# A change to a kernel

A Trainium2 kernel in Tile. Each change is traced through the code before it is run; then its result is given, and at the end why.

## The inputs

The reference program's inputs, by name, type and shape:

~~~text
L0_attn_x: float32 [16, 256, 256]
L0_attn_W_q: float32 [256, 256]
L0_attn_W_kv: float32 [256, 256]
L0_attn_W_o: float32 [256, 256]
L0_ffn_select_weight: float32 [8, 256, 8]
L0_ffn_select_mean_diff: float32 [8, 256]
L0_ffn_imp_center: float32 [8]
L0_ffn_imp_slope: float32 [8]
L0_ffn_lora_update: float32 [8, 256, 8]
L0_ffn_lora_degen: float32 [8, 256, 8]
L0_ffn_bias_w: float32 [8, 256]
L0_ffn_debias_w: float32 [8, 256]
L1_attn_W_qkv: float32 [768, 256]
L1_attn_W_o: float32 [256, 256]
L1_ffn_W_fc: float32 [1024, 256]
L1_ffn_W_proj: float32 [256, 1024]
~~~

## The kernel

This version passes the check below.

~~~python
from contextlib import ExitStack
import numpy as np
import concourse.bass as bass
import concourse.tile as tile
from concourse import mybir
from concourse.bass import ds, ts
from concourse._compat import with_exitstack
F32 = mybir.dt.float32
BF16 = mybir.dt.bfloat16
AF = mybir.ActivationFunctionType
ALU = mybir.AluOpType
AX = mybir.AxisListType
PSUM = bass.MemoryType.PSUM
P = 128
D = 256
S = 256
NB = 16
GB = 4
NG = NB // GB
H = 16
HD = 16
NE = 8
NR = 8
HID = 1024
GROUP = 64
NJ = 3 * D // HD
ZQ = H * S
VW = 18
LN_EPS = 1e-5
RMS_EPS = float(np.finfo(np.float32).eps)
TINY = 1e-8
C_ID, C_TRI, C_ONE, C_REV, C_MASK, C_FT, C_INV = 0, 128, 384, 386, 394, 530, 1042
C_ALL = C_INV + 3 * 2 * P
def constants():
    c = np.zeros((P, C_ALL), np.float64)
    c[:, C_ID : C_ID + P] = np.eye(P)
    c[:, C_TRI : C_TRI + S] = np.arange(S)[None, :] >= np.arange(P)[:, None]
    c[16::32, C_ONE] = 1.0
    c[:, C_REV : C_REV + NE] = NE - np.arange(NE)
    for n in range(NE):
        c[n, C_MASK + n * NR : C_MASK + (n + 1) * NR] = -1.0
        c[n, C_MASK + 64 + n * NR : C_MASK + 64 + (n + 1) * NR] = -1.0
        c[n, C_MASK + 128 + n] = 1.0
    n = np.arange(HD)
    f = np.zeros((HD, 2, 8))
    inv = np.zeros((3, HD, 8))
    for k in range(8):
        co, si = np.cos(2 * np.pi * k * n / HD), np.sin(2 * np.pi * k * n / HD)
        alt = (-1.0) ** n
        f[:, 0, k] = co / np.sqrt(16 if k == 0 else 8)
        f[:, 1, k] = alt / 4 if k == 0 else -si / np.sqrt(8)
        inv[0, :, k] = co / 16
        inv[1, :, k] = alt / 16 if k == 0 else -co / 16
        inv[2, :, k] = 0 if k == 0 else -si / 16
    ft = np.zeros((H, HD, 2, H, 8))
    iv = np.zeros((3, H, HD, H, 8))
    for h in range(H):
        ft[h, :, :, h, :] = f
        iv[:, h, :, h, :] = inv
    ft = ft.reshape(2, P, 2 * P)
    iv = iv.reshape(3, 2, P, P)
    for e in range(2):
        c[:, C_FT + e * 256 : C_FT + (e + 1) * 256] = ft[e]
        for m in range(3):
            at = C_INV + (m * 2 + e) * P
            c[:, at : at + P] = iv[m, e]
    return c.astype(np.float32)
@with_exitstack
def forward(ctx, tc, x, wq, wkv, wo0T, f0, degen, cs, wqkvT, wo1T, wfc, wproj, cst, out):
    nc = tc.nc
    V, A, G, T = nc.vector, nc.scalar, nc.gpsimd, nc.tensor
    const = ctx.enter_context(tc.tile_pool(name="const", bufs=1))
    ps_mm = ctx.enter_context(tc.tile_pool(name="ps_mm", bufs=3, space=PSUM))
    ps_sc = ctx.enter_context(tc.tile_pool(name="ps_sc", bufs=4, space=PSUM))
    ps_av = ctx.enter_context(tc.tile_pool(name="ps_av", bufs=1, space=PSUM))
    def bank(shape):
        return ps_mm.tile(shape, F32, tag="mm", name="mm")
    small = const.tile([P, C_FT], F32, name="small")
    nc.sync.dma_start(small, cst[:, 0:C_FT])
    ident = small[:, C_ID : C_ID + P]
    tri = small[:, C_TRI : C_TRI + S]
    onerow = small[:, C_ONE : C_ONE + 1]
    rev = small[:, C_REV : C_REV + NE]
    ones = const.tile([P, P], F32, name="ones")
    V.memset(ones, 1.0)
    mhalf = const.tile([P, 2 * 2 * H], F32, name="mhalf")
    V.memset(mhalf, -0.5)
    wf = const.tile([P, 2, 2, 2, P], F32, name="wf")
    gi = const.tile([P, 3, D], F32, name="gi")
    r0 = const.tile([P, 2, 136], F32, name="r0")
    r0b = const.tile([P, 136], F32, name="r0b")
    dg = const.tile([72, D], F32, name="dg")
    slope = const.tile([P, NE], F32, name="slope")
    center = const.tile([P, NE], F32, name="center")
    wp = const.tile([P, 2, NJ, 32], F32, name="wp")
    wo1 = const.tile([P, 2, D], F32, name="wo1")
    w1T = const.tile([P, 2, HID], F32, name="w1T")
    w2T = const.tile([P, HID // P, D], F32, name="w2T")
    xp = ctx.enter_context(tc.tile_pool(name="xp", bufs=2))
    def load_x(b):
        xt = xp.tile([P, 2, D], F32, tag="x", name="x")
        nc.sync.dma_start(xt, x[b].rearrange("(t p) d -> p t d", p=P))
        return xt
    loaded = {}
    with tc.tile_pool(name="setup", bufs=1) as sp:
        fi = sp.tile([P, C_ALL - C_FT], F32, name="fi")
        nc.sync.dma_start(fi, cst[:, C_FT:C_ALL])
        wqs = sp.tile([P, 2, 2, D], F32, name="wqs")
        nc.sync.dma_start(wqs[:, 0], wq.rearrange("(c p) d -> p c d", p=P))
        nc.sync.dma_start(wqs[:, 1], wkv.rearrange("(c p) d -> p c d", p=P))
        wos = sp.tile([P, 2, D], F32, name="wos")
        nc.sync.dma_start(wos, wo0T.rearrange("(c p) e -> p c e", p=P))
        loaded[0], loaded[1] = load_x(0), load_x(1)
        f0s = sp.tile([P, 2, 144], F32, name="f0s")
        nc.sync.dma_start(f0s, f0.rearrange("(c p) f -> p c f", p=P))
        nc.sync.dma_start(dg, degen)
        nc.sync.dma_start(center, cs[0:1, :].partition_broadcast(P))
        nc.sync.dma_start(slope, cs[1:2, :].partition_broadcast(P))
        wqr = sp.tile([P, 2, 3 * D], F32, name="wqr")
        nc.sync.dma_start(wqr, wqkvT.rearrange("(c p) e -> p c e", p=P))
        nc.sync.dma_start(wo1, wo1T.rearrange("(c p) e -> p c e", p=P))
        for s in range(2):
            for dc in range(2):
                ps = bank([P, 2, P])
                for e in range(2):
                    T.matmul(
                        ps.rearrange("p a f -> p (a f)"),
                        wqs[:, s, e, ts(dc, P)],
                        fi[:, ts(e, 256)],
                        start=(e == 0),
                        stop=(e == 1),
                    )
                V.tensor_copy(wf[:, dc, :, s, :], ps)
        for m in range(3):
            ps = bank([P, D])
            for e in range(2):
                at = C_INV - C_FT + (m * 2 + e) * P
                T.matmul(ps, fi[:, at : at + P], wos[:, e, :], start=(e == 0), stop=(e == 1))
            V.tensor_copy(gi[:, m, :], ps)
        V.tensor_copy(r0[:, :, 0:128], f0s[:, :, 0:128])
        V.tensor_scalar(r0[:, :, 128:136], f0s[:, :, 128:136], -2.0, None, ALU.mult)
        ps = bank([NE, 136])
        for lo, hi, by in ((0, 64, 128), (128, 136, 128), (64, 128, 136)):
            for c in range(2):
                T.matmul(
                    ps[:, lo:hi], f0s[:, c, by : by + NE], f0s[:, c, lo:hi],
                    start=(c == 0), stop=(c == 1),
                )
        rows = sp.tile([NE, 136], F32, name="rows")
        V.tensor_tensor(rows, ps, small[0:NE, C_MASK : C_MASK + 136], ALU.mult)
        ps = bank([P, 136])
        T.matmul(ps, ones[0:NE, :], rows, start=True, stop=True)
        V.tensor_copy(r0b, ps)
        G.memset(wp, 0.0)
        for c in range(2):
            G.tensor_copy(wp[:, c, :, 0:HD], wqr[:, c, :].rearrange("p (j d) -> p j d", d=HD))
        def ternary(w_dram, pool_tag, n_rows, n_cols):
            rc, gc = n_rows // P, n_cols // GROUP
            ng = rc * gc
            w = sp.tile([P, rc, n_cols], F32, tag="tw", name="tw")
            nc.sync.dma_start(w, w_dram.rearrange("(c p) f -> p c f", p=P))
            wg = w.rearrange("p c (g k) -> p (c g) k", k=GROUP)
            wb = sp.tile([P, ng, GROUP], BF16, tag="twb", name="twb")
            V.tensor_copy(wb, wg)
            tot = sp.tile([P, ng], F32, tag="ttot", name="ttot")
            V.tensor_reduce(tot, wb, AX.X, ALU.add, apply_absolute_value=True)
            sb = sp.tile([P, ng], BF16, tag="tsb", name="tsb")
            V.tensor_scalar(sb, tot, 1.0 / GROUP, None, ALU.mult)
            tiny = sp.tile([P, 1], BF16, tag="tiny", name="tiny")
            V.memset(tiny, TINY)
            sc = sp.tile([P, ng], F32, tag="tsc", name="tsc")
            V.tensor_tensor(sc, sb, tiny.to_broadcast([P, ng]), ALU.max)
            th = sp.tile([P, 2, ng], F32, tag="tth", name="tth")
            V.tensor_scalar(th[:, 0], sc, 257.0 / 512.0, None, ALU.mult)
            V.tensor_scalar(th[:, 1], sc, -257.0 / 512.0, None, ALU.mult)
            def wide(a):
                return a.unsqueeze(2).to_broadcast([P, ng, GROUP])
            up = sp.tile([P, ng, GROUP], F32, tag="tup", name="tup")
            dn = sp.tile([P, ng, GROUP], F32, tag="tdn", name="tdn")
            V.tensor_tensor(up, wb, wide(th[:, 0]), ALU.is_gt)
            V.tensor_tensor(dn, wb, wide(th[:, 1]), ALU.is_lt)
            G.tensor_tensor(up, up, dn, ALU.subtract)
            V.tensor_tensor(up, up, wide(sc), ALU.mult)
            G.tensor_tensor(up, up, wg, ALU.subtract)
            G.tensor_tensor(up, up, wg, ALU.add)
            return up.rearrange("p (c g) k -> p c (g k)", c=rc)
        t1 = ternary(wfc, "fc", HID, D)
        for kc in range(2):
            for q in range(2):
                ps = bank([P, 4, P])
                for i in range(4):
                    T.transpose(ps[:, i, :], t1[:, q * 4 + i, ts(kc, P)], ident)
                A.copy(w1T[:, kc, ts(q, 512)], ps.rearrange("p i f -> p (i f)"))
        t2 = ternary(wproj, "proj", D, HID)
        for q in range(4):
            ps = bank([P, 2, 2, P])
            for i in range(2):
                for c in range(2):
                    T.transpose(ps[:, i, c, :], t2[:, c, ts(q * 2 + i, P)], ident)
            A.copy(
                w2T[:, q * 2 : q * 2 + 2, :].rearrange("p i f -> p (i f)"),
                ps.rearrange("p i c f -> p (i c f)"),
            )
    wk = ctx.enter_context(tc.tile_pool(name="wk", bufs=2))
    one = ctx.enter_context(tc.tile_pool(name="one", bufs=1))
    st = ctx.enter_context(tc.tile_pool(name="st", bufs=4))
    def transposed(src, tag, bufs):
        ps = bank([P, 2, S])
        for t in range(2):
            for c in range(2):
                T.transpose(ps[:, c, ts(t, P)], src[:, t, ts(c, P)], ident)
        xT = wk.tile([P, 2, S], F32, tag=tag, name=tag, bufs=bufs)
        A.copy(xT, ps)
        return xT
    def rsqrt(dst, src, scale, eps, n):
        G.tensor_scalar(dst, src, scale, eps, ALU.mult, ALU.add)
        G.tensor_tensor(dst, dst, mhalf[:, 0:n], ALU.pow)
    def layernorm(y, dst):
        sta = st.tile([P, 2, 6], F32, tag="sta", name="sta")
        mv = st.tile([P, 2, 2], F32, tag="mv", name="mv")
        for t in range(2):
            V.bn_stats(sta[:, t, :], y[:, t, :])
            V.bn_aggr(mv[:, t, :], sta[:, t, :])
        rs = st.tile([P, 2], F32, tag="rs", name="rs")
        rsqrt(rs, mv[:, :, 1], 1.0, LN_EPS, 2)
        for t in range(2):
            V.tensor_scalar(
                dst[:, t, :], y[:, t, :], mv[:, t, 0:1], rs[:, t : t + 1], ALU.subtract, ALU.mult
            )
    x2s, x2Ts, x3s = {}, {}, {}
    def front(b):
        xt = loaded.pop(b) if b in loaded else load_x(b)
        xT = transposed(xt, "xT", 2)
        yield
        pq = []
        ss = st.tile([P, 2, 2 * H], F32, tag="ss", name="ss")
        for t in range(2):
            ps = bank([P, 2, 2 * H, 8])
            for c in range(2):
                T.matmul(
                    ps.rearrange("p a s k -> p (a s k)"),
                    xT[:, c, ts(t, P)],
                    wf[:, c].rearrange("p a s f -> p (a s f)"),
                    start=(c == 0),
                    stop=(c == 1),
                )
            sq = wk.tile([P, 2, 2 * H, 8], F32, tag="sq", name="sq", bufs=1)
            A.activation(sq, ps, AF.Square)
            V.tensor_reduce(ss[:, t, :], sq.rearrange("p a s k -> p s a k"), AX.XY, ALU.add)
            pq.append(ps)
        rn = st.tile([P, 2, 2 * H], F32, tag="rn", name="rn")
        G.tensor_tensor(
            rn.rearrange("p t s -> p (t s)"),
            ss.rearrange("p t s -> p (t s)"),
            mhalf,
            ALU.pow,
        )
        qk = []
        for t in range(2):
            n = wk.tile([P, 2, 2 * H, 8], F32, tag="qk", name="qk")
            V.tensor_tensor(
                n, pq[t], rn[:, t, :].unsqueeze(1).unsqueeze(3).to_broadcast([P, 2, 2 * H, 8]), ALU.mult
            )
            qk.append(n.rearrange("p a (s h) k -> p a s (h k)", s=2))
        yield
        ps = bank([P, 2, S])
        for a in range(2):
            for t in range(2):
                T.transpose(ps[:, a, ts(t, P)], qk[t][:, a, 0, :], ident)
        qT = wk.tile([P, 2, S], F32, tag="qT", name="qT", bufs=1)
        A.copy(qT, ps)
        cu = bank([P, 2, S])
        for a in range(2):
            T.matmul(cu[:, a, :], qk[0][:, a, 1, :], tri, start=True, stop=False)
            T.matmul(cu[:, a, P:S], qk[1][:, a, 1, :], tri[:, 0:P], start=False, stop=True)
        pd = wk.tile([P, 3, S], F32, tag="pd", name="pd", bufs=1)
        cr = wk.tile([P, S], F32, tag="cr", name="cr", bufs=1)
        V.tensor_tensor(pd[:, 0:2, :], qT, cu, ALU.mult)
        V.tensor_tensor(pd[:, 2, :], qT[:, 0, :], cu[:, 1, :], ALU.mult)
        V.tensor_tensor(cr, qT[:, 1, :], cu[:, 0, :], ALU.mult)
        G.tensor_tensor(pd[:, 2, :], pd[:, 2, :], cr, ALU.add)
        yield
        ps = bank([P, 2, D])
        for t in range(2):
            for m in range(3):
                T.matmul(ps[:, t, :], pd[:, m, ts(t, P)], gi[:, m, :], start=(m == 0), stop=(m == 2))
        y = wk.tile([P, 2, D], F32, tag="y", name="y")
        V.tensor_tensor(y, ps, xt, ALU.add)
        x1 = wk.tile([P, 2, D], F32, tag="x1", name="x1", bufs=1)
        layernorm(y, x1)
        yield
        xT = transposed(x1, "xT", 2)
        x1sq = st.tile([P, 2], F32, tag="x1sq", name="x1sq")
        for t in range(2):
            sq = wk.tile([P, D], F32, tag="sq1", name="sq1", bufs=1)
            A.activation(sq, x1[:, t, :], AF.Square, accum_out=x1sq[:, t : t + 1])
        ps = bank([P, 2, 136])
        for t in range(2):
            for c in range(2):
                T.matmul(ps[:, t, :], xT[:, c, ts(t, P)], r0[:, c, :], start=(c == 0), stop=(c == 1))
        f = wk.tile([P, 2, 136], F32, tag="f", name="f", bufs=1)
        V.tensor_tensor(f, ps, r0b.unsqueeze(1).to_broadcast([P, 2, 136]), ALU.add)
        yield
        c2 = wk.tile([P, 2, 64], F32, tag="c2", name="c2", bufs=1)
        G.tensor_tensor(c2, f[:, :, 0:64], f[:, :, 0:64], ALU.mult)
        def e16(name):
            return st.tile([P, 2, NE], F32, tag=name, name=name, bufs=2)
        def per_token(a):
            return a.unsqueeze(2).to_broadcast([P, 2, NE])
        def per_expert(a):
            return a.unsqueeze(1).to_broadcast([P, 2, NE])
        num = e16("num")
        V.tensor_reduce(num, c2.rearrange("p t (n s) -> p t n s", s=NR), AX.X, ALU.add)
        z = e16("z")
        V.tensor_tensor(z, f[:, :, 128:136], per_token(x1sq), ALU.add)
        V.reciprocal(z, z)
        V.tensor_tensor(z, num, z, ALU.mult)
        V.tensor_tensor(z, z, per_expert(center), ALU.subtract)
        V.tensor_tensor(z, z, per_expert(slope), ALU.mult)
        gate = e16("gate")
        A.activation(gate, z, AF.Exp, scale=-1.0)
        V.tensor_scalar(gate, gate, 1.0, None, ALU.add)
        V.reciprocal(gate, gate)
        top = st.tile([P, 2], F32, tag="top", name="top", bufs=2)
        V.tensor_reduce(top, gate, AX.X, ALU.max)
        oh = e16("oh")
        V.tensor_tensor(oh, gate, per_token(top), ALU.is_equal)
        V.tensor_tensor(oh, oh, per_expert(rev), ALU.mult)
        first = st.tile([P, 2], F32, tag="first", name="first", bufs=2)
        V.tensor_reduce(first, oh, AX.X, ALU.max)
        V.tensor_tensor(oh, oh, per_token(first), ALU.is_equal)
        keep = st.tile([P, 2], F32, tag="keep", name="keep", bufs=2)
        V.tensor_scalar(keep, top, -1.0, 2.0, ALU.mult, ALU.add)
        mk = wk.tile([P, 2, 72], F32, tag="mk", name="mk", bufs=1)
        V.tensor_tensor(mk[:, :, 64:72], oh, per_token(top), ALU.mult)
        for t in range(2):
            V.tensor_tensor(
                mk[:, t, 0:64].rearrange("p (n r) -> p n r", r=NR),
                f[:, t, 64:128].rearrange("p (n r) -> p n r", r=NR),
                mk[:, t, 64:72].unsqueeze(2).to_broadcast([P, NE, NR]),
                ALU.mult,
            )
        yield
        ps = bank([72, 2, P])
        for t in range(2):
            T.transpose(ps[:, t, :], mk[:, t, :], ident)
        mT = wk.tile([72, 2, P], F32, tag="mT", name="mT", bufs=1)
        A.copy(mT, ps)
        ps = bank([P, 2, D])
        for t in range(2):
            T.matmul(ps[:, t, :], mT[:, t, :], dg, start=True, stop=True)
        y = wk.tile([P, 2, D], F32, tag="y", name="y")
        for t in range(2):
            V.scalar_tensor_tensor(
                y[:, t, :], x1[:, t, :], keep[:, t : t + 1], ps[:, t, :], ALU.mult, ALU.add
            )
        x2 = wk.tile([P, 2, D], F32, tag="x2", name="x2", bufs=2 * GB)
        layernorm(y, x2)
        x2s[b] = x2
        yield
        x2Ts[b] = transposed(x2, "x2T", GB)
        yield
    def attention(i):
        zt = one.tile([P, NJ * S], F32, tag="zt", name="zt")
        ztv = zt.rearrange("p (l j) -> p j l", j=NJ)
        for jp in range(NJ // 2):
            ps = ps_sc.tile([P, 2, S], F32, tag="sc", name="sc")
            for jj in range(2):
                for c in range(2):
                    for g in range(GB):
                        T.matmul(
                            ps[32 * g : 32 * g + 32, jj, :],
                            wp[:, c, jp * 2 + jj, :],
                            x2Ts[i * GB + g][:, c, :],
                            start=(c == 0),
                            stop=(c == 1),
                        )
            dst = ztv[:, jp * 2 : jp * 2 + 2, :]
            if jp % 2:
                V.tensor_scalar(dst, ps, onerow, None, ALU.add)
            else:
                A.activation(dst, ps, AF.Identity, bias=onerow)
            if jp % 2:
                yield
        def part(g, rows, which, h, at=0, n=S):
            lo = which * ZQ + h * S + at
            return zt[32 * g : 32 * g + rows, lo : lo + n]
        nm = one.tile([P, GB, H, 2], F32, tag="nm", name="nm")
        for h in range(H):
            sc = [ps_sc.tile([P, 2, S], F32, tag="sc", name="sc") for _ in range(GB)]
            for t in range(2):
                for g in range(GB):
                    T.matmul(
                        sc[g][:, t, :], part(g, HD, 0, h, t * P, P), part(g, HD, 1, h),
                        start=True, stop=True,
                    )
            for g in range(GB):
                V.tensor_reduce(nm[:, g, h, :], sc[g], AX.X, ALU.max, negate=True)
            yield
        ps = bank([P, P])
        T.transpose(ps, nm.rearrange("p g h t -> p (g h t)"), ident)
        nmT = one.tile([P, P], F32, tag="nmT", name="nmT")
        A.copy(nmT, ps)
        for g in range(GB):
            nc.sync.dma_start(
                zt[32 * g + HD : 32 * g + HD + 1, 0:ZQ].rearrange("o (c q) -> o c q", q=P),
                nmT[32 * g : 32 * g + 32, :],
            )
        v = one.tile([P, GB, H, 2, VW], F32, tag="v", name="v")
        for g in range(GB):
            for half in range(2):
                ps = bank([P, 8, 2, VW])
                for h in range(8):
                    for c in range(2):
                        T.transpose(
                            ps[:, h, c, :],
                            part(g, VW, 2, half * 8 + h, c * P, P),
                            ident[32 * g : 32 * g + VW, 32 * g : 32 * g + VW],
                        )
                A.copy(v[:, g, ts(half, 8)], ps)
            yield
        o = one.tile([P, 2 * GB, D], F32, tag="o", name="o")
        def weights(h):
            sc = [ps_sc.tile([P, 2, S], F32, tag="sc", name="sc") for _ in range(GB)]
            for c in range(2):
                for g in range(GB):
                    T.matmul(
                        sc[g][:, c, :], part(g, HD + 1, 1, h, c * P, P), part(g, HD + 1, 0, h),
                        start=True, stop=True,
                    )
            es = []
            for g in range(GB):
                e = wk.tile([P, 2, S], F32, tag="es", name="es", bufs=6)
                A.activation(e, sc[g], AF.Exp, scale=HD ** -0.5)
                es.append(e)
            return es
        def values(h, es):
            av = ps_av.tile([P, 2 * GB, VW], F32, tag="av", name="av")
            for g in range(GB):
                for t in range(2):
                    for c in range(2):
                        T.matmul(
                            av[:, g * 2 + t, :], es[g][:, c, ts(t, P)], v[:, g, h, c, :],
                            start=(c == 0), stop=(c == 1),
                        )
            rc = st.tile([P, 2 * GB, 1], F32, tag="rc", name="rc")
            V.reciprocal(rc, av[:, :, HD : HD + 1])
            V.tensor_tensor(
                o[:, :, ts(h, HD)], av[:, :, 0:HD], rc.to_broadcast([P, 2 * GB, HD]), ALU.mult
            )
        for h in range(H):
            values(h, weights(h))
            yield
        for g in range(GB):
            b = i * GB + g
            oT = transposed(o[:, 2 * g : 2 * g + 2, :], "xT", 2)
            ps = bank([P, 2, D])
            for t in range(2):
                for c in range(2):
                    T.matmul(ps[:, t, :], oT[:, c, ts(t, P)], wo1[:, c, :], start=(c == 0), stop=(c == 1))
            y = wk.tile([P, 2, D], F32, tag="y", name="y")
            V.tensor_tensor(y, ps, x2s.pop(b), ALU.add)
            x3 = wk.tile([P, 2, D], F32, tag="x3", name="x3", bufs=GB)
            layernorm(y, x3)
            x3s[b] = x3
            yield
    def back(b):
        x3 = x3s.pop(b)
        xT = transposed(x3, "xT", 2)
        yield
        h = wk.tile([P, HID // P, S], F32, tag="h", name="h", bufs=1)
        acc = wk.tile([P, 2, S], F32, tag="acc", name="acc", bufs=1)
        for q in range(HID // P // 2):
            ps = bank([P, 2, S])
            for i in range(2):
                for c in range(2):
                    T.matmul(
                        ps[:, i, :], w1T[:, c, ts(q * 2 + i, P)], xT[:, c, :], start=(c == 0), stop=(c == 1)
                    )
            r = wk.tile([P, 2, S], F32, tag="r", name="r")
            A.activation(r, ps, AF.Relu)
            hq = h[:, q * 2 : q * 2 + 2, :]
            V.tensor_tensor(hq, r, r, ALU.mult)
            if q == 0:
                G.tensor_tensor(acc, hq, hq, ALU.mult)
            else:
                h2 = wk.tile([P, 2, S], F32, tag="h2", name="h2", bufs=1)
                G.tensor_tensor(h2, hq, hq, ALU.mult)
                G.tensor_tensor(acc, acc, h2, ALU.add)
            yield
        ps = bank([P, 2, D])
        for t in range(2):
            for k in range(HID // P):
                T.matmul(
                    ps[:, t, :], h[:, k, ts(t, P)], w2T[:, k, :], start=(k == 0), stop=(k == HID // P - 1)
                )
        pm = bank([P, 2])
        for t in range(2):
            for i in range(2):
                T.matmul(pm[:, t : t + 1], acc[:, i, ts(t, P)], ones[:, 0:1], start=(i == 0), stop=(i == 1))
        ms = st.tile([P, 2], F32, tag="ms", name="ms")
        V.tensor_copy(ms, pm)
        rs = st.tile([P, 2], F32, tag="rr", name="rr")
        rsqrt(rs, ms, 1.0 / HID, RMS_EPS, 2)
        y = wk.tile([P, 2, D], F32, tag="y", name="y")
        for t in range(2):
            V.scalar_tensor_tensor(
                y[:, t, :], ps[:, t, :], rs[:, t : t + 1], x3[:, t, :], ALU.mult, ALU.add
            )
        yo = wk.tile([P, 2, D], F32, tag="yo", name="yo", bufs=1)
        layernorm(y, yo)
        nc.sync.dma_start(out[b].rearrange("(t p) d -> p t d", p=P), yo)
        yield
    def together(a, b):
        live = [a, b]
        while live:
            live = [s for s in live if next(s, live) is not live]
    def rest(i):
        if i > 0:
            for g in range(GB):
                yield from back((i - 1) * GB + g)
        if i + 1 < NG:
            for g in range(GB):
                yield from front((i + 1) * GB + g)
    for g in range(GB):
        for _ in front(g):
            pass
    for i in range(NG):
        together(attention(i), rest(i))
    for g in range(GB):
        for _ in back((NG - 1) * GB + g):
            pass
def kernel(**inputs):
    import concourse.bacc as bacc
    from concourse.bass_utils import run_bass_kernel_spmd
    a = {k: np.asarray(v) for k, v in inputs.items()}
    dn = lambda w: np.transpose(w, (1, 0, 2)).reshape(D, NE * NR)
    arrays = {
        "x": a["L0_attn_x"],
        "wq": a["L0_attn_W_q"],
        "wkv": a["L0_attn_W_kv"],
        "wo0T": a["L0_attn_W_o"].T,
        "f0": np.concatenate(
            [
                dn(a["L0_ffn_select_weight"]),
                dn(a["L0_ffn_lora_update"]),
                a["L0_ffn_select_mean_diff"].T,
                a["L0_ffn_debias_w"].T,
            ],
            axis=1,
        ),
        "degen": np.concatenate(
            [np.transpose(a["L0_ffn_lora_degen"], (0, 2, 1)).reshape(NE * NR, D), a["L0_ffn_bias_w"]], axis=0
        ),
        "cs": np.stack([a["L0_ffn_imp_center"], a["L0_ffn_imp_slope"]]),
        "wqkvT": a["L1_attn_W_qkv"].T,
        "wo1T": a["L1_attn_W_o"].T,
        "wfc": a["L1_ffn_W_fc"],
        "wproj": a["L1_ffn_W_proj"],
        "cst": constants(),
    }
    arrays = {f"in_{k}": np.ascontiguousarray(v) for k, v in arrays.items()}
    nc = bacc.Bacc("TRN2", target_bir_lowering=False, num_devices=1)
    args = [
        nc.dram_tensor(k, v.shape, mybir.dt.from_np(v.dtype), kind="ExternalInput").ap() for k, v in arrays.items()
    ]
    o = nc.dram_tensor("out_0", (NB, S, D), F32, kind="ExternalOutput").ap()
    with tile.TileContext(nc) as tc:
        forward(tc, *args, o)
    r = run_bass_kernel_spmd(nc, [arrays], core_ids=[0])
    return r.results[0]["out_0"]
~~~

## The check

Each version is built for the chip and then run in the instruction-level simulator with its race detector on. The run must end, and the outputs must be finite and agree with the reference within bounds. A version can fail by a data race, a semaphore race, a deadlock, NaN or inf, wrong values, a read of memory that it has not written, or a refusal by the build. The simulator fills memory that was never written with NaN and refuses most reads of bytes that still belong to an earlier tile. Tile gives a tile its slot at its first write; tiles of one tag take their slots in the order in which the code first writes them, while other ready work may be reordered; a deadlock over slots is found when the kernel is built.

## Change 1, to the kernel above

~~~diff
--- before.py
+++ after.py
@@ -3,7 +3,7 @@
 import concourse.bass as bass
 import concourse.tile as tile
 from concourse import mybir
-from concourse.bass import ds, ts
+from concourse.bass import ts
 from concourse._compat import with_exitstack
 F32 = mybir.dt.float32
 BF16 = mybir.dt.bfloat16
@@ -24,18 +24,18 @@
 HID = 1024
 GROUP = 64
 NJ = 3 * D // HD
+JT = 8
 ZQ = H * S
 VW = 18
 LN_EPS = 1e-5
 RMS_EPS = float(np.finfo(np.float32).eps)
 TINY = 1e-8
-C_ID, C_TRI, C_ONE, C_REV, C_MASK, C_FT, C_INV = 0, 128, 384, 386, 394, 530, 1042
+C_ID, C_TRI, C_REV, C_MASK, C_FT, C_INV = 0, 128, 384, 392, 528, 1040
 C_ALL = C_INV + 3 * 2 * P
 def constants():
     c = np.zeros((P, C_ALL), np.float64)
     c[:, C_ID : C_ID + P] = np.eye(P)
     c[:, C_TRI : C_TRI + S] = np.arange(S)[None, :] >= np.arange(P)[:, None]
-    c[16::32, C_ONE] = 1.0
     c[:, C_REV : C_REV + NE] = NE - np.arange(NE)
     for n in range(NE):
         c[n, C_MASK + n * NR : C_MASK + (n + 1) * NR] = -1.0
@@ -79,7 +79,6 @@
     nc.sync.dma_start(small, cst[:, 0:C_FT])
     ident = small[:, C_ID : C_ID + P]
     tri = small[:, C_TRI : C_TRI + S]
-    onerow = small[:, C_ONE : C_ONE + 1]
     rev = small[:, C_REV : C_REV + NE]
     ones = const.tile([P, P], F32, name="ones")
     V.memset(ones, 1.0)
@@ -92,10 +91,16 @@
     dg = const.tile([72, D], F32, name="dg")
     slope = const.tile([P, NE], F32, name="slope")
     center = const.tile([P, NE], F32, name="center")
-    wp = const.tile([P, 2, NJ, 32], F32, name="wp")
+    wqr = const.tile([P, 2, 3 * D], F32, name="wqr")
     wo1 = const.tile([P, 2, D], F32, name="wo1")
     w1T = const.tile([P, 2, HID], F32, name="w1T")
     w2T = const.tile([P, HID // P, D], F32, name="w2T")
+    chunks = []
+    for i in range(2):
+        cb = const.tile([P, JT, GB, 32], F32, name=f"chunks{i}")
+        G.memset(cb, 0.0)
+        G.memset(cb[:, :, :, HD : HD + 1], 1.0)
+        chunks.append(cb)
     xp = ctx.enter_context(tc.tile_pool(name="xp", bufs=2))
     def load_x(b):
         xt = xp.tile([P, 2, D], F32, tag="x", name="x")
@@ -116,7 +121,6 @@
         nc.sync.dma_start(dg, degen)
         nc.sync.dma_start(center, cs[0:1, :].partition_broadcast(P))
         nc.sync.dma_start(slope, cs[1:2, :].partition_broadcast(P))
-        wqr = sp.tile([P, 2, 3 * D], F32, name="wqr")
         nc.sync.dma_start(wqr, wqkvT.rearrange("(c p) e -> p c e", p=P))
         nc.sync.dma_start(wo1, wo1T.rearrange("(c p) e -> p c e", p=P))
         for s in range(2):
@@ -151,9 +155,6 @@
         ps = bank([P, 136])
         T.matmul(ps, ones[0:NE, :], rows, start=True, stop=True)
         V.tensor_copy(r0b, ps)
-        G.memset(wp, 0.0)
-        for c in range(2):
-            G.tensor_copy(wp[:, c, :, 0:HD], wqr[:, c, :].rearrange("p (j d) -> p j d", d=HD))
         def ternary(w_dram, pool_tag, n_rows, n_cols):
             rc, gc = n_rows // P, n_cols // GROUP
             ng = rc * gc
@@ -227,7 +228,7 @@
             V.tensor_scalar(
                 dst[:, t, :], y[:, t, :], mv[:, t, 0:1], rs[:, t : t + 1], ALU.subtract, ALU.mult
             )
-    x2s, x2Ts, x3s = {}, {}, {}
+    x2s, x3s = {}, {}
     def front(b):
         xt = loaded.pop(b) if b in loaded else load_x(b)
         xT = transposed(xt, "xT", 2)
@@ -358,29 +359,33 @@
         layernorm(y, x2)
         x2s[b] = x2
         yield
-        x2Ts[b] = transposed(x2, "x2T", GB)
-        yield
     def attention(i):
+        x2T = [transposed(x2s[i * GB + g], "x2T", GB) for g in range(GB)]
         zt = one.tile([P, NJ * S], F32, tag="zt", name="zt")
         ztv = zt.rearrange("p (l j) -> p j l", j=NJ)
-        for jp in range(NJ // 2):
-            ps = ps_sc.tile([P, 2, S], F32, tag="sc", name="sc")
-            for jj in range(2):
+        for step in range(2 * NJ // JT):
+            t, jt = divmod(step, NJ // JT)
+            cb = chunks[step % 2]
+            ps = bank([P, GB, JT, HD])
+            for g in range(GB):
                 for c in range(2):
-                    for g in range(GB):
-                        T.matmul(
-                            ps[32 * g : 32 * g + 32, jj, :],
-                            wp[:, c, jp * 2 + jj, :],
-                            x2Ts[i * GB + g][:, c, :],
-                            start=(c == 0),
-                            stop=(c == 1),
-                        )
-            dst = ztv[:, jp * 2 : jp * 2 + 2, :]
-            if jp % 2:
-                V.tensor_scalar(dst, ps, onerow, None, ALU.add)
-            else:
-                A.activation(dst, ps, AF.Identity, bias=onerow)
-            if jp % 2:
+                    T.matmul(
+                        ps[:, g].rearrange("p j d -> p (j d)"),
+                        x2T[g][:, c, ts(t, P)],
+                        wqr[:, c, ts(jt, JT * HD)],
+                        start=(c == 0),
+                        stop=(c == 1),
+                    )
+            V.tensor_copy(cb[:, :, :, 0:HD].rearrange("p j g d -> p g j d"), ps)
+            for jq in range(JT // 4):
+                ps = ps_sc.tile([P, 4, P], F32, tag="sc", name="sc")
+                for jj in range(4):
+                    T.transpose(ps[:, jj, :], cb[:, jq * 4 + jj].rearrange("p g d -> p (g d)"), ident)
+                dst = ztv[:, jt * JT + jq * 4 : jt * JT + jq * 4 + 4, ts(t, P)]
+                if jq % 2:
+                    V.tensor_copy(dst, ps)
+                else:
+                    A.copy(dst, ps)
                 yield
         def part(g, rows, which, h, at=0, n=S):
             lo = which * ZQ + h * S + at
@@ -453,7 +458,7 @@
             yield
         for g in range(GB):
             b = i * GB + g
-            oT = transposed(o[:, 2 * g : 2 * g + 2, :], "xT", 2)
+            oT = transposed(o[:, 2 * g : 2 * g + 2, :], "oT", 1)
             ps = bank([P, 2, D])
             for t in range(2):
                 for c in range(2):
@@ -484,9 +489,8 @@
             if q == 0:
                 G.tensor_tensor(acc, hq, hq, ALU.mult)
             else:
-                h2 = wk.tile([P, 2, S], F32, tag="h2", name="h2", bufs=1)
-                G.tensor_tensor(h2, hq, hq, ALU.mult)
-                G.tensor_tensor(acc, acc, h2, ALU.add)
+                G.tensor_tensor(r, hq, hq, ALU.mult)
+                G.tensor_tensor(acc, acc, r, ALU.add)
             yield
         ps = bank([P, 2, D])
         for t in range(2):
@@ -507,9 +511,8 @@
             V.scalar_tensor_tensor(
                 y[:, t, :], ps[:, t, :], rs[:, t : t + 1], x3[:, t, :], ALU.mult, ALU.add
             )
-        yo = wk.tile([P, 2, D], F32, tag="yo", name="yo", bufs=1)
-        layernorm(y, yo)
-        nc.sync.dma_start(out[b].rearrange("(t p) d -> p t d", p=P), yo)
+        layernorm(y, y)
+        nc.sync.dma_start(out[b].rearrange("(t p) d -> p t d", p=P), y)
         yield
     def together(a, b):
         live = [a, b]
~~~

### Trace

1. The hunks in order.
 a. The `ds` import is dropped and `JT = 8` is added.
 b. `C_ONE` goes, so the later constant offsets become 384, 392, 528 and 1040. `onerow` goes too.
 c. `wp` (const) becomes `wqr` (moved from setup to const). Two const tiles `chunks0` and `chunks1`, [128, 8, 4, 32] F32, are memset by GpSimd.
 d. The setup lines that filled `wp` are removed.
 e. `x2Ts` goes. Tag `x2T` (4 slots) is now filled at the start of `attention`.
 f. The projection into `zt` becomes matmul into a `mm` bank, VectorE copy to a chunk, transpose into an `sc` bank, then copy to `zt`.
 g. The tail's transpose moves from tag `xT` to new tag `oT`, 1 slot.
 h. In `back`, `h2` becomes a reuse of `r`, and `yo` becomes an in-place `layernorm(y, y)`.

2. Constants. Does an offset overlap? ID is 0..127, TRI 128..383, REV 384..391, MASK 392..527 (136 columns), FT 528..1039 and INV from 1040. `small` holds 528 columns, so `C_MASK + 136` ends exactly at its edge. `fi` holds 1808 − 528 = 1280 columns. INV starts at 512 in it and needs 768, which is 1280. No printed line still uses `onerow`, `C_ONE`, `wp` or `ds(`. This closes.

3. The matmul of step 0: `divmod(0, 6)` gives t=0, jt=0. `bank([P, GB, JT, HD])` is 4·8·16 = 512 fp32, one 2 KiB bank. For each g, `x2T[g][:, c, ts(t, P)]` is [feature 128, token 128] and `wqr[:, c, ts(jt, 128)]` is 128 columns, e = j·16+d for j 0..7. The output is tokens by (j, d). Step 5 takes columns 640..767, and step 11 gives t=1, jt=5. All 48 j's and both token halves are covered by 12 steps.

4. Can the four accumulation groups in one bank spoil each other? As the Trainium skill's PSUM page states, `first_mm` clears the bits of the whole bank but not the data. The loop has g outside c: group g runs c=0 (start) and c=1 before group g+1 starts. A finished group's data is not accumulated onto again. Only one group is open at a time, so the sums stand.

5. The chunk copy `V.tensor_copy(cb[:, :, :, 0:HD].rearrange("p j g d -> p g j d"), ps)`. Output steps are g 32, j 128, d 1, with counts 4, 8, 16. The input is the contiguous (g, j, d), so the shapes agree. There are three free dimensions plus the partition, within the 4-D pattern. VectorE may read PSUM and write SBUF. Bytes d = 16 hold 1.0 and d = 17..31 hold 0 from the two GpSimd memsets, and no later line writes them.

6. The transpose input `cb[:, jq * 4 + jj].rearrange("p g d -> p (g d)")` is 128 contiguous floats, fully written. The output partition is 32g+d and its column is the token. Four 128-column outputs fill one `sc` bank. Each transpose may clear the bits, but nothing accumulates there.

7. Does `zt` get the same contents as before? `dst = ztv[:, jt*8 + jq*4 : +4, ts(t, P)]` writes zt[32g+d, l·48+j] with l = t·128+token, the same place as the earlier `ps[32g.., jj, l]` copy. The middle trip step 7, jq 1 gives t=1, jt=1, j 12..15, l 128..255. The last gives j 44..47. Row 16 becomes 1.0, as the bias gave, and rows 17..31 become 0. `part(g, VW, 2, ...)` reads rows 0..17: the ones column serves the denominator at `HD`, and row 17 is zero. All 128 rows of every column are written before any read.

8. Is the query's row 16 still handled? `zt[32g+16, 0:ZQ]` is overwritten by the DMA of `nmT`. The maximum pass reads only HD = 16 rows. The weights pass reads 17, after the DMA. The keys keep 1.0. The access history orders the copies, the DMA and the matmuls.

9. Chunk reuse: step 2 writes chunk 0 while the transposes of step 0 may still read it. They are the same tile, never reallocated, so the write waits on those reads by the tracked dependency. The same holds between step 10 and the next group's step 0, since 12 is even.

10. Could the two chunks share one slot of the `bufs=1` const pool? Both are assigned to the variable `cb`, and a tag taken from the variable would make the second wait for ever on the first, which is used later. The call passes `name=f"chunks{i}"`, so the explicit names differ. How an explicit name sets the default tag is not printed. With distinct names the two are most naturally distinct tiles, but this remains a residual risk.

11. Slots of `x2T`: four tiles are written at the start of `attention(i)` and last read in step 11. The next four come in `attention(i+1)`, later in code, so four slots suffice. The four `transposed` calls pass through three `mm` banks, each freed by its `A.copy`. `x2s` is only read there and popped in the tail. Every `front` of the group has run, because `together` exhausts both generators. Tag `x2` has 8 slots for at most 4 held plus 4 new.

12. Do the added yields disturb bank order? Attention now yields 24+16+4+16+4 = 64 times. `rest` yields at most 4·6 + 4·7 = 52. The `mm` bank of a projection step is consumed before its first yield, and the `sc` bank before its own yield. Thus no bank is held across a yield here. `x3` slots: `back` of the previous group is emitted in the first 24 rounds, before the tail at rounds 61..64.

13. `oT` with one slot: transposed, read by the output matmuls in the same trip, then reused for the next g. The next write waits only on earlier matmuls, so no cycle arises.

14. Reuse of `r`: VectorE computes `hq = r*r`, then GpSimd writes `r = hq*hq`, then `acc += r`. The write after VectorE's read is a tracked dependency. GpSimd works on SBUF only. At q=0 `r` is not reused. Values match `h2`.

15. `layernorm(y, y)`: `bn_stats` of both halves precede the two `tensor_scalar` calls, and the statistics are in `mv` and `rs`. Each call reads and writes exactly the same addresses. The Trainium skill's VectorE page warns about partial overlap under the two-port mode. With identical patterns each port writes only the half that it read, so the warning does not apply. The DMA then reads `y`, and its slot is held until that read ends.

16. Space: const changes by −12288 (`wp`) + 6144 (`wqr`) + 8192 (chunks) − 8 = +2040 bytes. `wk` changes by +2048 (`oT`) − 2048 (`h2`) − 2048 (`yo`) = −2048. Setup loses 6144. The total does not grow in either phase.

17. Weighing: layout, slots, space and operands all close. The riskiest new access is the transpose of the whole 32-wide chunk rows, which needs ones and zeros where the copy does not write. It closes with `G.memset(cb, 0.0)` and `G.memset(cb[:, :, :, HD : HD + 1], 1.0)`. The residual doubt is the chunk tag in step 10. The forecast is a pass.

Verdict before the run: it passes the check (chance of passing: 88 in 100).

### Result

The version passed the check.

## Why change 1 passed

A near version deadlocked:

~~~text
DeadlockException: Deadlock detected!
Tile x2T_1063 (needed by I-1064, InstTensorCopy from kernel.py::214) is waiting for a slot of tag 'x2T' (without tag= or offset=, a tile's tag is its name) of pool 'wk' (bufs=4); all of that tag's slots are held by x2T_400, x2T_542, x2T_686, x2T_830.
Tile x_3470 (needed by I-3471, InstDMACopy from kernel.py::107) is waiting for a slot of tag 'x' (without tag= or offset=, a tile's tag is its name) of pool 'xp' (bufs=2); all of that tag's slots are held by x_1313, x_1546.
[cut]
~~~

From that version to this one:

~~~diff
--- before.py
+++ after.py
@@ -229,5 +229,5 @@
                 dst[:, t, :], y[:, t, :], mv[:, t, 0:1], rs[:, t : t + 1], ALU.subtract, ALU.mult
             )
-    x2s, x2Ts, x3s = {}, {}, {}
+    x2s, x3s = {}, {}
     def front(b):
         xt = loaded.pop(b) if b in loaded else load_x(b)
@@ -360,7 +360,6 @@
         x2s[b] = x2
         yield
-        x2Ts[b] = transposed(x2, "x2T", GB)
-        yield
     def attention(i):
+        x2T = [transposed(x2s[i * GB + g], "x2T", GB) for g in range(GB)]
         zt = one.tile([P, NJ * S], F32, tag="zt", name="zt")
         ztv = zt.rearrange("p (l j) -> p j l", j=NJ)
@@ -373,5 +372,5 @@
                     T.matmul(
                         ps[:, g].rearrange("p j d -> p (j d)"),
-                        x2Ts[i * GB + g][:, c, ts(t, P)],
+                        x2T[g][:, c, ts(t, P)],
                         wqr[:, c, ts(jt, JT * HD)],
                         start=(c == 0),
@@ -460,5 +459,5 @@
         for g in range(GB):
             b = i * GB + g
-            oT = transposed(o[:, 2 * g : 2 * g + 2, :], "xT", 2)
+            oT = transposed(o[:, 2 * g : 2 * g + 2, :], "oT", 1)
             ps = bank([P, 2, D])
             for t in range(2):
~~~

The easiest place to break is the life of tag `x2T`, because the projection now draws from the three `mm` banks through `ps = bank([P, GB, JT, HD])`, as the fronts do. `x2T = [transposed(x2s[i * GB + g], "x2T", GB) for g in range(GB)]` keeps it right: the next four tiles are written only after every read of the previous four in code order.

In the near version `front` ended with `x2Ts[b] = transposed(x2, "x2T", GB)`. Batch 4 reaches that in round 8 and batch 5 in round 16, while the old four are read until the projection's last step, in round 23. The message shows this wait: x2T_1063, needed by I-1064, while x2T_400, x2T_542, x2T_686 and x2T_830 hold all 4 slots.

The rest of the cycle is cut. Likely, each stalled copy keeps its `mm` bank, so two stalled copies leave one. The next front needs two banks at once for `pq`, and the later projection banks queue behind it. The deciding rule, from the check's text, is that tiles of one tag are first written in code order.

The starting kernel also wrote `x2T` in `front`. Its projection ran in `ps_sc`, so the old readers could finish without an `mm` bank.

On a chip. No chip run of this version is shown, and a pass in the simulator leaves that open.

The trace in hindsight. Step 11 decided it: the next four tiles "come in `attention(i+1)`, later in code, so four slots suffice", and they pass through the `mm` banks. Step 12 adds that no bank is held across a yield in the code. Neither asks what would happen if the write stayed in `front`, and step 17 ranks the chunk transpose as riskiest instead of this bank and slot cycle.

Recounted: 64 attention yields, at most 52 in `rest`, +2040 bytes in const.

Step 10 rested on a guess about how an explicit name sets the tag. The message's "without tag= or offset=, a tile's tag is its name" supports it, and the pass closes the doubt.

To carry over. When a stage is moved onto a PSUM tag that interleaved producers also use, check whether a producer's copy can stall on a slot whose last readers now need that same tag, and write the next tiles after those reads in code order.
